# A change to a kernel

A Trainium2 kernel in Tile. Each change is traced through the code before it is run; then its result is given, and at the end why.

## The kernel

This version passes the check below. Parts that the changes do not touch are left out, as marked.

~~~python
import math
from contextlib import ExitStack
import numpy as np
import concourse.bacc as bacc
import concourse.bass as bass
import concourse.bass_utils as bass_utils
import concourse.tile as tile
from concourse import mybir
from concourse._compat import with_exitstack
from concourse.masks import make_identity
F32 = mybir.dt.float32
BF16 = mybir.dt.bfloat16
I32 = mybir.dt.int32
U32 = mybir.dt.uint32
AF = mybir.ActivationFunctionType
OP = mybir.AluOpType
AX = mybir.AxisListType
PSUM = bass.MemoryType.PSUM
DRAM = bass.MemoryType.DRAM
# ... lines 20 to 25 stand in the diff
KD = D // P
CH = 17
G = CH * P
TB = 4
TG = 7
TL = 5
# ... lines 32 to 36 left out
def network(ctx: ExitStack, tc: tile.TileContext, a, out, n_nodes: int, n_edges: int):
    nc = tc.nc
    NT = a["x"].shape[0] // NP
    NE, _, F = a["L0_ffn_W1"].shape
    KF = F // P
    J = n_edges // G
    MAXI = NT * (J + 1)
    IW = -(-MAXI // 512) * 512
    NG = -(-NT // TG)
    blocks = [(t, min(TB, NT - t)) for t in range(0, NT, TB)]
    const = ctx.enter_context(tc.tile_pool(name="const", bufs=1))
    dram = ctx.enter_context(tc.tile_pool(name="dram", bufs=1, space=DRAM))
    held = ctx.enter_context(tc.tile_pool(name="held", bufs=1))
    identf = const.tile([P, P], F32, name="identf")
# ... lines 51 to 54 left out
    nc.gpsimd.iota(iota_i, pattern=[[1, P]], base=0, channel_multiplier=0)
    iota = const.tile([P, P], F32, name="iota")
# ... lines 57 to 60 left out
    nc.gpsimd.iota(base_i, pattern=[[NP, NT]], base=0, channel_multiplier=0)
    tile_base = const.tile([P, NT], F32, name="tile_base")
    nc.vector.tensor_copy(tile_base, base_i)
    ones = const.tile([P, P], F32, name="ones")
    nc.vector.memset(ones, 1.0)
    eps = const.tile([P, 1], F32, name="eps")
    nc.vector.memset(eps, EPS)
    pidx = const.tile([P, 1], F32, name="pidx")
    diag = const.tile([P, P], F32, name="diag")
    nc.vector.scalar_tensor_tensor(
        diag, identf, 1.0, iota, op0=OP.mult, op1=OP.mult, accum_out=pidx
# ... lines 72 to 76 left out
    blank = held.tile([P, D + 2], F32, name="blank")
# ... lines 78 to 92 left out
    def row_to_all(pool, ap, name):
        n = 1
        for s in ap.shape:
            n *= s
        t = pool.tile([P, n], F32, name=name)
        nc.sync.dma_start(t, bass.AP(tensor=ap.tensor, offset=ap.offset, ap=[[0, P], [1, n]]))
        return t
    def edge_ranges():
        CW = -(-n_edges // P)
        with tc.tile_pool(name="rng", bufs=1) as pool, tc.tile_pool(
            name="rng_ps", bufs=2, space=PSUM
        ) as ps:
# ... lines 105 to 118 left out
            col = pool.tile([NT, 16], F32, name="col")
            c = lambda i: col[:, i : i + 1]
            def to_col(i, lhsT, rhs):
                p = ps.tile([P, 512], F32, name="p")
                nc.tensor.matmul(p[:NT, :1], lhsT, rhs, start=True, stop=True)
                nc.vector.tensor_copy(c(i), p[:NT, :1])
                return c(i)
            after = pool.tile([P, P], F32, name="after")
            nc.vector.memset(after, 0.0)
            nc.vector.tensor_copy(after[:, 0 : P - 1], identf[:, 1:P])
            upto = pool.tile([P, P], F32, name="upto")
# ... lines 130 to 211 left out
            it = pool.tile([NT, IW], F32, name="it")
            nc.vector.tensor_copy(it, ii)
            for w in range(0, IW, 512):
                step = pool.tile([NT, 512], F32, name="step", bufs=2)
# ... lines 216 to 228 left out
                to = pool.tile([1, 512], I32, name="to", bufs=2)
# ... lines 230 to 238 left out
        with tc.tile_pool(name="lst", bufs=2) as pool, tc.tile_pool(
            name="lst_ps", bufs=2, space=PSUM
        ) as ps:
# ... lines 242 to 268 left out
                pt = ps.tile([P, 4, P], F32, name="pt")
# ... lines 270 to 291 left out
    def normalize(pool, outs, ins, keep=None):
        n, p = len(ins), ins[0].shape[0]
        mv = keep if keep is not None else pool.tile([P, TB, 2], F32, name="mv")
        for j, x in enumerate(ins):
            st = pool.tile([P, 6], F32, name="st", bufs=4)
            nc.vector.bn_stats(st[:p], x)
            nc.vector.bn_aggr(mv[:p, j, :], st[:p])
        nc.scalar.activation(mv[:p, :n, 1:2], mv[:p, :n, 1:2], AF.Sqrt, bias=eps[:p])
        nc.vector.reciprocal(mv[:p, :n, 1:2], mv[:p, :n, 1:2])
        for j, (o, x) in enumerate(zip(outs, ins)):
            nc.vector.tensor_scalar(
                o, x, mv[:p, j, 0:1], mv[:p, j, 1:2], op0=OP.subtract, op1=OP.mult
            )
    def transpose_to(xT, ps, ins, func=AF.Copy):
        n, q = len(ins), ins[0].shape[0]
        for k in range(KD):
            pt = ps.tile([P, TB, P], F32, name="pt")
            for j, x in enumerate(ins):
                nc.tensor.transpose(pt[:, j, :q], x[:, k * P : (k + 1) * P], identf[:q, :q])
            nc.scalar.activation(
                xT[:, k, : n * q].rearrange("p (j q) -> p j q", q=q), pt[:, :n, :q], func
            )
# ... lines 314 to 323 left out
                    pr = pool.tile([P, D], F32, name="pr", bufs=2)
# ... lines 325 to 329 left out
    def cur_pools(st):
        return dict(
# ... lines 332 to 337 left out
            acc=st.enter_context(tc.tile_pool(name="e_acc", bufs=1, space=PSUM)),
# ... lines 339 to 355 left out
        for h, (lo, hi) in enumerate(parts):
# ... lines 357 to 376 left out
        own = pl["m"].tile([P, CH, P], F32, name="own")
# ... lines 378 to 512 left out
    def gat_edges(H, table, er, er_d, acc, after):
        d = D // H
        w = gat_width(H)
        HW = CH + 2
        HR = H * HW - 2
# ... lines 518 to 520 left out
        with ExitStack() as st:
            one = st.enter_context(tc.tile_pool(name="one", bufs=1))
            zp = st.enter_context(tc.tile_pool(name="z", bufs=4))
            big = st.enter_context(tc.tile_pool(name="big", bufs=2))
            sml = st.enter_context(tc.tile_pool(name="sml", bufs=3))
            ps = st.enter_context(tc.tile_pool(name="ps", bufs=2, space=PSUM))
# ... lines 527 to 564 left out
                s["pq"] = pq = ps.tile([P, 512], F32, name="pq")
                nc.scalar.copy(pq[:, X : X + CH], dl_all[:, t * CH : (t + 1) * CH])
                nc.scalar.copy(pq[:NP, X + CH : X + CH + 1], pidx[:NP])
                own = big.tile([NP, CH * P], BF16, name="own")
# ... lines 569 to 594 left out
            def cast(t):
                S[t]["wt"] = wt = big.tile([P, CH, NP], F32, name="wt")
                if H > 1:
                    nc.scalar.copy(wt, S[t]["oh"])
            def scores(t):
                s = S[t]
                el, er3 = slots[t % SLOTS], s["er3"]
                nc.scalar.copy(
                    el.rearrange("p (h c) -> p c h", h=H)[:, 1 : 1 + CH, :], s["z"][:, :, w : w + H]
                )
                pt = s["pq"][:HR, 0 : 3 * P]
                for i in range(3):
# ... lines 607 to 620 stand in the diff
                nc.vector.tensor_sub(v[:, 0], v[:, 0], v[:, 1])
                s["ex"] = ex = sml.tile([HR, P], F32, name="ex")
                nc.scalar.activation(ex, v[:, 0], AF.Exp)
            def back(t):
                s = S[t]
                nc.tensor.transpose(s["pq"][:, L : L + HR], s["ex"], identf[:HR, :HR])
            def scale(t):
                s = S[t]
                z, wt, pq = s["z"], s["wt"], s["pq"]
# ... lines 630 to 643 left out
            def add_up(t, c0, c1):
                if t < 0:
                    return
                s = S[t]
                if c0 == 0:
                    s["pacc"] = ps.tile([P, 512], F32, name="pacc", bufs=1)
                for c in range(c0, c1):
                    nc.tensor.matmul(
                        s["pacc"][:NP, 0:w], s["wt"][:, c, :], s["z"][:, c, 0:w],
                        start=(c == 0), stop=(c == CH - 1),
                    )
            def end(t):
                s = S[t]
                nc.vector.scalar_tensor_tensor(
                    s["old"], s["pacc"][:NP, 0:w], keep[:NP, t : t + 1], s["old"],
                    op0=OP.mult, op1=OP.add,
# ... lines 660 to 666 stand in the diff
                    S[t]["z"] = fetch(zp, table, w + H, t)
                    prefetch(t)
                far(0)
                near(0)
                far(1)
                for t in range(NT + 2):
                    here = t < NT
                    p = t - 1 if t <= NT else -1
                    if t + 3 < NT:
                        prefetch(t + 3)
                    if here:
# ... lines 678 to 692 stand in the diff
                        far(t + 2)
                    if t + 3 < NT:
                        S[t + 3]["z"] = fetch(zp, table, w + H, t + 3)
                    if 0 <= t - 2:
                        S[t - 2].clear()
    def mean_edges(table, acc, after):
        w = D + 1
        with ExitStack() as st:
            zp = st.enter_context(tc.tile_pool(name="z", bufs=3))
            big = st.enter_context(tc.tile_pool(name="big", bufs=2))
            sml = st.enter_context(tc.tile_pool(name="sml", bufs=3))
            ps = st.enter_context(tc.tile_pool(name="ps", bufs=2, space=PSUM))
# ... lines 705 to 748 left out
    src_all = lists.tile([P, NT * CH], I32, name="src_all")
    dl_all = lists.tile([P, NT * CH], F32, name="dl_all")
    w_all = lists.tile([P, NT * CH], F32, name="w_all")
    m_all = lists.tile([P, NT, 2], F32, name="m_all")
    table1 = dram.tile([NT * NP, gat_width(2) + 2], F32, name="table1")
    table2 = dram.tile([NT * NP, gat_width(1) + 1], F32, name="table2")
# ... lines 755 to 762 stand in the diff
    sums2 = dram.tile([(NT + TL) * NP + P - NP, gat_width(1)], F32, name="sums2")
    sums3 = dram.tile([(NT + TL) * NP + P - NP, D + 1], F32, name="sums3")
    with tc.tile_pool(name="g1w", bufs=1) as wpool, tc.tile_pool(name="g1", bufs=2) as work, tc.tile_pool(
        name="g1p", bufs=2, space=PSUM
    ) as ps:
# ... lines 768 to 770 left out
        for t0, n in blocks:
            xb = work.tile([NP, TB, D], F32, name="xb", bufs=3)
            nc.scalar.dma_start(xb[:, :n, :], x_in[:, t0 : t0 + n, :])
            normalize(work, [xb[:, j, :] for j in range(n)], [xb[:, j, :] for j in range(n)])
            xT = work.tile([P, KD, TB * NP], F32, name="xT")
            transpose_to(xT, ps, [xb[:, j, :] for j in range(n)])
            rows = work.tile([NP, TB, D + 4], F32, name="rows")
# ... lines 778 to 780 left out
                pz = ps.tile([P, 512], F32, name="pz")
# ... lines 782 to 791 left out
            nc.scalar.dma_start(
                table1[t0 * NP : (t0 + n) * NP, :].rearrange("(j p) w -> p j w", p=NP), rows[:, :n, :]
            )
        none = wpool.tile([NT, 2 * P], BF16, name="none")
        nc.vector.memset(none, 0.0)
        for v, k in ((er1_d, 6), (er2_d, 3)):
            nc.sync.dma_start(
                v[:, :, CH:, :].rearrange("t k c e -> t k (c e)"),
                none.unsqueeze(1).to_broadcast([NT, k, 2 * P]),
            )
        for v in (sums1, sums2, sums3):
            nc.sync.dma_start(
                v[NT * NP : (NT + TL) * NP, :].rearrange("(j p) w -> p j w", p=NP),
                blank[:NP, 0 : v.shape[1]].unsqueeze(1).to_broadcast([NP, TL, v.shape[1]]),
            )
            nc.sync.dma_start(v[(NT + TL) * NP :, :], blank[: P - NP, 0 : v.shape[1]])
    gat_general(2, table1, er1, sums1, m_all)
    with tc.tile_pool(name="g2w", bufs=1) as wpool:
        wl = gat_weights(wpool, a["L0_gnn_W2"], a["L0_gnn_al2"], a["L0_gnn_ar2"], 1)
        b1 = row_to_all(wpool, a["L0_gnn_b1"], "b1")
# ... lines 812 to 814 left out
        def after1(t, sums, sml, ps):
            d = D // 2
            v = sums.rearrange("p (h f) -> p h f", h=2)
            rs = sml.tile([NP, 2], F32, name="rs")
# ... lines 819 to 826 left out
            hT = sml.tile([P, KD, NP], F32, name="hT")
            def turn():
                pz = ps.tile([P, 512], F32, name="pz")
                pt = pz[:, 0 : KD * NP].rearrange("p (k q) -> p k q", k=KD)
                for k in range(KD):
                    nc.tensor.transpose(pt[:, k, :], hb[:, k * P : (k + 1) * P], identf[:NP, :NP])
                nc.scalar.activation(hT, pt, AF.Relu)
            def table_rows():
                pz = ps.tile([P, 512], F32, name="pz")
# ... lines 836 to 839 left out
                r = out_rows[t // TL % 2]
                nc.scalar.copy(r[:, t % TL, 1:], pz[:NP, 0 : D + 2])
                if t % TL == TL - 1:
                    t0 = t + 1 - TL
                    to = table2[t0 * NP : (t + 1) * NP, :].rearrange("(j p) w -> p j w", p=NP)
# ... lines 845 to 1093 stand in the diff
    colsum = tail.tile([P, KD, NT], F32, name="colsum")
    with tc.tile_pool(name="f2w", bufs=1) as wpool:
        w1 = wpool.tile([P, KD, D], F32, name="w1")
        w2 = wpool.tile([P, KD, D], F32, name="w2")
        nc.sync.dma_start(w1, a["L1_gnn_W1"].rearrange("(k p) f -> p k f", p=P))
        nc.sync.dma_start(w2, a["L1_gnn_W2"].rearrange("(k p) f -> p k f", p=P))
        b1r = wpool.tile([KD, P], F32, name="b1r")
        nc.sync.dma_start(b1r, a["L1_gnn_b1"].rearrange("(k p) -> k p", p=P))
        b1 = wpool.tile([P, KD], F32, name="b1")
        with tc.tile_pool(name="f2p", bufs=1, space=PSUM) as ps:
            pt = ps.tile([P, P], F32, name="pt")
            nc.tensor.transpose(pt[:, :KD], b1r, identf[:KD, :KD])
            nc.vector.tensor_copy(b1, pt[:, :KD])
        b2 = wpool.tile([1, D], F32, name="b2")
        nc.sync.dma_start(b2, a["L1_gnn_b2"].rearrange("(o d) -> o d", o=1))
        gamma = row_to_all(wpool, a["L1_gnn_gamma"], "gamma")
# ... lines 1110 to 1117 stand in the diff
            def network(sums):
                rs = sml.tile([NP, 1], F32, name="rs")
                nc.vector.tensor_scalar(rs, sums[:, D : D + 1], 1e-6, None, op0=OP.max)
                nc.vector.reciprocal(rs, rs)
                ag = sml.tile([NP, D], F32, name="ag")
                nc.scalar.activation(ag, sums[:, 0:D], AF.Copy, scale=rs)
                pt = ps.tile([P, KD, P], F32, name="pt", bufs=1)
# ... lines 1125 to 1128 left out
                ph = ps.tile([P, KD, P], F32, name="ph", bufs=1)
                hT = sml.tile([P, KD, NP], F32, name="hT")
# ... lines 1131 to 1137 left out
                py = ps.tile([P, 512], F32, name="py", bufs=1)
                nc.tensor.matmul(py[:NP, :D], ones[0:1, :NP], b2, start=True, stop=False)
                for f in range(KD):
                    nc.tensor.matmul(
                        py[:NP, :D], hT[:, f, :], w2[:, f, :], start=False, stop=(f == KD - 1)
                    )
                yb = sml.tile([NP, D], F32, name="yb")
                nc.vector.tensor_add(yb, x4[:, 0:D], py[:NP, :D])
# ... lines 1146 to 1153 stand in the diff
                nc.sync.dma_start(x6_d[rows, :], x6)
            def turn():
                pt = ps.tile([P, KD, P], F32, name="pt", bufs=1)
                for k in range(KD):
                    nc.tensor.transpose(pt[:, k, :NP], x6[:, k * P : (k + 1) * P], identf[:NP, :NP])
                nc.scalar.copy(x6T[:, :, rows], pt[:, :, :NP])
                real = min((t + 1) * NP, n_nodes)
                nc.vector.tensor_reduce(colsum[:, :, t : t + 1], x6T[:, :, t * NP : real], AX.X, OP.add)
# ... lines 1162 to 1164 left out
    with tc.tile_pool(name="f3w", bufs=1) as wpool, tc.tile_pool(name="f3", bufs=2) as work, tc.tile_pool(
        name="f3p", bufs=2, space=PSUM
    ) as ps, tc.tile_pool(name="f3h", bufs=3, space=PSUM) as ps_h:
# ... lines 1168 to 1172 left out
        beta = row_to_all(wpool, a["L1_ffn_beta"], "beta")
# ... lines 1174 to 1176 left out
        py = ps.tile([P, 512], F32, name="py")
# ... lines 1178 to 1192 left out
        nc.vector.tensor_scalar(load, lg, float(n_nodes), None, op0=OP.mult)
# ... lines 1194 to 1202 left out
        top = wpool.tile([1, 8], F32, name="top")
        nc.vector.max(top, lg)
        at = wpool.tile([1, 8], U32, name="at")
        nc.vector.max_index(at, top, lg)
        gate = wpool.tile([1, 2], F32, name="gate")
        nc.vector.tensor_copy(gate, top[:, 0:2])
        softmax(gate, 2, "sm3")
        py = ps.tile([P, 512], F32, name="py")
# ... lines 1211 to 1213 left out
        w1 = wpool.tile([P, 2, KD, F], F32, name="w1")
        w2 = wpool.tile([P, 2, KF, D], F32, name="w2")
        b1 = wpool.tile([P, 2 * KF], F32, name="b1")
        b2 = wpool.tile([1, 2, D], F32, name="b2")
# ... lines 1218 to 1227 left out
            pt = ps.tile([P, 512], F32, name="py")
# ... lines 1229 to 1236 left out
            hT = work.tile([P, 2 * KF, TB * P], F32, name="hT")
            for s in range(2):
                for f in range(KF):
                    ph = ps_h.tile([P, TB * P], F32, name="ph")
# ... lines 1241 to 1247 left out
            yb = work.tile([P, TB, D], F32, name="yb")
# ... lines 1249 to 1254 left out
                py = ps.tile([P, 512], F32, name="py")
# ... lines 1256 to 1275 left out
    src, dst = np.asarray(inputs["src"]), np.asarray(inputs["dst"])
    w = np.asarray(inputs["edge_weight"])
    n, e = x.shape[0], src.shape[0]
    rows = -(-n // NP) * NP
# ... lines 1280 to 1296 left out
~~~

## The check

Each version is built for the chip and then run in the instruction-level simulator with its race detector on. The run must end, and the outputs must be finite and agree with the reference within bounds. A version can fail by a data race, a semaphore race, a deadlock, NaN or inf, wrong values, a read of memory that it has not written, or a refusal by the build. The simulator fills memory that was never written with NaN and refuses most reads of bytes that still belong to an earlier tile. Tile gives a tile its slot at its first write; tiles of one tag take their slots in the order in which the code first writes them, while other ready work may be reordered; a deadlock over slots is found when the kernel is built. The race detector takes semaphore waits and drains, with what follows from them, as order. Queue order serves between TensorE's matmuls and transposes, except in the row-tile case below; on another engine it does not order a compute instruction's write after an earlier compute instruction's read, whatever the distance. It also counts as data races, when nothing orders them, two engines on one PSUM bank and 32-partition quadrant, reads included; two matmuls from different row tiles of one tiling mode into one bank and quadrant; and two Pool instructions in which different Q7 cores both read or both write the same 16 partitions, the cores being counted from each operand's start partition. A wait on an engine's compute instruction covers its earlier compute instructions. Most reads of SBUF or PSUM bytes last written under another tensor's name are refused, padding included.

## Change 1, to the kernel above

~~~diff
--- before.py
+++ after.py
@@ -20,6 +20,7 @@
 SP = mybir.EngineType.SP
 DVE = mybir.EngineType.DVE
 PE = mybir.EngineType.PE
+ACT = mybir.EngineType.Activation
 P = 128
 NP = 125
 D = 256
@@ -607,14 +608,14 @@
                     nc.tensor.transpose(pt[:, i * P : (i + 1) * P], el[:, i : i + HR], identf)
                 E = sml.tile([HR, P], F32, name="E")
                 nc.vector.tensor_reduce(E, er3.rearrange("r i e -> r e i"), AX.X, OP.add)
-                f = sml.tile([HR, 3 * P], F32, name="f")
+                f = sml.tile([HR, 3 * P], F32, name="f", bufs=2)
                 nc.vector.tensor_tensor_scan(f, s["mask"][:, 0 : 3 * P], pt, -BIG, op0=OP.add, op1=OP.max)
-                g = sml.tile([HR, 2 * P], F32, name="g")
+                g = sml.tile([HR, 2 * P], F32, name="g", bufs=2)
                 nc.vector.tensor_tensor_scan(
                     g[:, ::-1], s["mask"][:, 3 * P : P : -1], f[:, 3 * P - 1 : P - 1 : -1], -BIG,
                     op0=OP.add, op1=OP.max,
                 )
-                v = sml.tile([HR, 2, P], F32, name="v")
+                v = sml.tile([HR, 2, P], F32, name="v", bufs=2)
                 nc.vector.tensor_add(v[:, 0], pt[:, P : 2 * P], E)
                 nc.vector.tensor_add(v[:, 1], g[:, 0:P], E)
                 nc.vector.scalar_tensor_tensor(v, v, SLOPE, v, op0=OP.mult, op1=OP.max)
@@ -660,7 +661,7 @@
                 )
                 s["after"] = after(t, s["old"], sml, ps)
             def step(t, i):
-                if 0 <= t < NT:
+                if 0 <= t < NT and S[t]["after"][i]:
                     S[t]["after"][i]()
             with tc.manual_schedule():
                 for t in range(3):
@@ -678,15 +679,20 @@
                         cast(t)
                         scores(t)
                     step(t - 2, 0)
-                    add_up(p, 0, 9)
+                    add_up(p, 0, 4)
+                    step(t - 2, 1)
+                    add_up(p, 4, 8)
                     if here:
                         back(t)
-                    step(t - 2, 1)
-                    add_up(p, 9, CH)
+                    step(t - 2, 2)
+                    add_up(p, 8, 12)
                     if t + 1 < NT:
                         near(t + 1)
+                    step(t - 2, 3)
+                    add_up(p, 12, CH)
                     if here:
                         scale(t)
+                    step(t - 2, 4)
                     if 0 <= p:
                         end(p)
                     if t + 2 < NT:
@@ -755,8 +761,7 @@
     table3 = dram.tile([NT * NP, D + 1], F32, name="table3")
     er1_d = dram.tile([NT, 6, CH + 2, P], BF16, name="er1_d")
     er2_d = dram.tile([NT, 3, CH + 2, P], BF16, name="er2_d")
-    x2_d = dram.tile([NT * NP, D], F32, name="x2_d")
-    x3_d = dram.tile([NT * NP, D], F32, name="x3_d")
+    x2_d = dram.tile([NT * NP + P - NP, D], F32, name="x2_d")
     x5_d = dram.tile([NT * NP, D], F32, name="x5_d")
     x6_d = dram.tile([NT * NP, D], F32, name="x6_d")
     sums1 = dram.tile([(NT + TL) * NP + P - NP, gat_width(2)], F32, name="sums1")
@@ -845,249 +850,299 @@
                     for q in (slice(0, 112), slice(112, NP)):
                         nc.sync.dma_start(to[q], r[q, :, 0 : D + 2])
                     nc.scalar.copy(er2[:NP, t0 : t + 1, :], r[:, :, D + 2 :])
-            return turn, table_rows
+            return turn, None, table_rows, None, None
         gat_edges(2, table1, er1, er1_d, sums1, after1)
     gat_general(1, table2, er2, sums2, m_all)
-    with tc.tile_pool(name="g3w", bufs=1) as wpool:
+    N = NT * NP
+    EC = -(-N // P) + 1
+    NC = 512
+    MB = 2 * N // P + NE
+    assert NE * EC + NE <= NC and MB <= P
+    xn_d = dram.tile([N, D], F32, name="xn_d")
+    y_d = dram.tile([2 * N + NC * P, D], F32, name="y_d")
+    mix = tc.alloc_tile_pool(name="mix", bufs=1, side="right")
+    free = mix.tile([P, NE], F32, name="free")
+    nc.vector.tensor_scalar(free, iota[:, :NE], float(EC * P), None, op0=OP.mult)
+    with tc.tile_pool(name="g3w", bufs=1) as wpool, tc.tile_pool(name="g3p", bufs=1, space=PSUM) as ps_l:
         gb2 = row_to_all(wpool, a["L0_gnn_b2"], "gb2")
-        xbs = []
+        wg = wpool.tile([P, KD, NE], F32, name="wg")
+        nc.sync.dma_start(wg, a["L0_ffn_Wg"].rearrange("(k p) e -> p k e", p=P))
+        bg = wpool.tile([1, NE], F32, name="bg")
+        nc.sync.dma_start(bg, a["L0_ffn_bg"].rearrange("(o e) -> o e", o=1))
+        less = wpool.tile([P, P], F32, name="less")
+        nc.vector.tensor_scalar(less, iota, pidx, None, op0=OP.is_gt)
+        col_i = wpool.tile([P, NE * EC], I32, name="col_i")
+        nc.gpsimd.iota(col_i, pattern=[[P, NE * EC]], base=0, channel_multiplier=0)
+        col_f = wpool.tile([P, NE * EC], F32, name="col_f")
+        nc.vector.tensor_copy(col_f, col_i)
+        node_i = wpool.tile([P, 2, NT], I32, name="node_i")
+        nc.gpsimd.iota(node_i, pattern=[[N, 2], [NP, NT]], base=1, channel_multiplier=1)
+        node = wpool.tile([P, 2, NT], F32, name="node")
+        nc.vector.tensor_copy(node, node_i)
+        listed = ps_l.tile([P, 512], F32, name="listed")
+        batch = {}
         def after2(t, sums, sml, ps):
             if t % TL == 0:
                 xb = sml.tile([NP, TL, D], F32, name="xb", bufs=2)
                 nc.sync.dma_start(xb, x_in[:, t : t + TL, :])
                 nc.vector.tensor_add(xb, xb, gb2[:NP].unsqueeze(1).to_broadcast([NP, TL, D]))
-                xbs.append(xb)
-            xs = xbs[t // TL]
-            xb = xs[:, t % TL, :]
+                batch[t // TL] = xb, sml.tile([NP, TL, D], F32, name="xn", bufs=2)
+            xs, xns = batch[t // TL]
+            x2, xn = xs[:, t % TL, :], xns[:, t % TL, :]
             rs = sml.tile([NP, 1], F32, name="rs")
             nc.vector.tensor_scalar(rs, sums[:, 0:1], 1e-30, None, op0=OP.max)
             nc.vector.reciprocal(rs, rs)
+            xT = sml.tile([P, KD, NP], F32, name="xT", bufs=2)
+            pick = sml.tile([NP, 3, NE], F32, name="pick", bufs=2)
+            low = sml.tile([NP, 2, P], F32, name="low", bufs=2)
+            high = sml.tile([NP, 2, NE * EC], F32, name="high", bufs=1)
+            pz = []
             def add():
-                nc.vector.scalar_tensor_tensor(xb, sums[:, 1:], rs, xb, op0=OP.mult, op1=OP.add)
+                nc.vector.scalar_tensor_tensor(x2, sums[:, 1:], rs, x2, op0=OP.mult, op1=OP.add)
+                st = sml.tile([NP, 6], F32, name="st", bufs=2)
+                mv = sml.tile([NP, 2], F32, name="mv", bufs=2)
+                nc.vector.bn_stats(st, x2)
+                nc.vector.bn_aggr(mv, st)
+                nc.scalar.activation(mv[:, 1:2], mv[:, 1:2], AF.Sqrt, bias=eps[:NP])
+                nc.vector.reciprocal(mv[:, 1:2], mv[:, 1:2])
+                nc.vector.tensor_scalar(xn, x2, mv[:, 0:1], mv[:, 1:2], op0=OP.subtract, op1=OP.mult)
                 if t % TL == TL - 1:
-                    to = x2_d[(t + 1 - TL) * NP : (t + 1) * NP, :].rearrange("(j p) d -> p j d", p=NP)
-                    for q in (slice(0, 112), slice(112, NP)):
-                        nc.sync.dma_start(to[q], xs[q])
-            return add, lambda: None
+                    rows = slice((t + 1 - TL) * NP, (t + 1) * NP)
+                    for to, v in ((x2_d, xs), (xn_d, xns)):
+                        to = to[rows, :].rearrange("(j p) d -> p j d", p=NP)
+                        for q in (slice(0, 112), slice(112, NP)):
+                            nc.sync.dma_start(to[q], v[q])
+            def turn():
+                pz.append(ps.tile([P, 512], F32, name="pz", bufs=1))
+                pt = pz[0][:, 0 : KD * NP].rearrange("p (k q) -> p k q", k=KD)
+                for k in range(KD):
+                    nc.tensor.transpose(pt[:, k, :], xn[:, k * P : (k + 1) * P], identf[:NP, :NP])
+                nc.scalar.copy(xT, pt)
+            def gate():
+                pg = pz[0][:NP, 256 : 256 + NE]
+                for k in range(KD):
+                    nc.tensor.matmul(pg, xT[:, k, :], wg[:, k, :], start=(k == 0), stop=False)
+                nc.tensor.matmul(pg, ones[0:1, :NP], bg, start=False, stop=True)
+                gs = sml.tile([NP, NE], F32, name="gs", bufs=2)
+                nc.scalar.copy(gs, pg)
+                top = sml.tile([NP, 8], F32, name="top", bufs=2)
+                nc.vector.max(top, gs)
+                at = sml.tile([NP, 8], U32, name="at", bufs=2)
+                nc.vector.max_index(at, top, gs)
+                e2 = sml.tile([NP, 2], F32, name="e2", bufs=2)
+                nc.vector.tensor_copy(e2, at[:, 0:2])
+                nc.vector.tensor_tensor(
+                    pick[:, 0:2, :], iota[:NP, :NE].unsqueeze(1).to_broadcast([NP, 2, NE]),
+                    e2.unsqueeze(2).to_broadcast([NP, 2, NE]), OP.is_equal,
+                )
+                nc.vector.tensor_add(pick[:, 2, :], pick[:, 0, :], pick[:, 1, :])
+            def rank():
+                pr = pz[0][:, 272 : 272 + 2 * NE]
+                nc.tensor.matmul(pr[:NP, 0:NE], less[:NP, :NP], pick[:, 2, :], start=True, stop=True)
+                nc.tensor.matmul(pr[:, NE:], ones[:NP, :], pick[:, 2, :], start=True, stop=True)
+                at_row = sml.tile([NP, NE], F32, name="at_row", bufs=2)
+                nc.vector.tensor_add(at_row, free[:NP], pr[:NP, 0:NE])
+                pos = sml.tile([NP, 2], F32, name="pos", bufs=2)
+                for s in range(2):
+                    nc.vector.scalar_tensor_tensor(
+                        pick[:, s, :], pick[:, s, :], 1.0, at_row, op0=OP.mult, op1=OP.mult,
+                        accum_out=pos[:, s : s + 1],
+                    )
+                nc.vector.tensor_add(free, free, pr[:, NE:])
+                within = sml.tile([NP, 2], I32, name="within", bufs=2)
+                nc.vector.tensor_copy(within, pos)
+                nc.vector.tensor_single_scalar(within, within, P - 1, OP.bitwise_and)
+                nc.vector.tensor_sub(pos, pos, within)
+                nc.vector.tensor_tensor(
+                    low, iota[:NP].unsqueeze(1).to_broadcast([NP, 2, P]),
+                    within.unsqueeze(2).to_broadcast([NP, 2, P]), OP.is_equal,
+                )
+                for s in range(2):
+                    nc.vector.tensor_scalar(
+                        high[:, s, :], col_f[:NP], pos[:, s : s + 1], node[:NP, s, t : t + 1],
+                        op0=OP.is_equal, op1=OP.mult,
+                    )
+            def enter():
+                for s in range(2):
+                    nc.tensor.matmul(
+                        listed[:, 0 : NE * EC], low[:, s, :], high[:, s, :],
+                        start=(t + s == 0), stop=(t + s == NT),
+                    )
+            return add, turn, gate, rank, enter
         gat_edges(1, table2, er2, er2_d, sums2, after2)
-    CAP = NT * NP + P
-    MB = 2 * NT * NP // P + NE
-    xs_d = dram.tile([NE * CAP + NE * P, D], F32, name="xs_d")
-    ys_d = dram.tile([MB * P, D], F32, name="ys_d")
-    place = held.tile([NP, NT, 2], I32, name="place")
-    expert = held.tile([NP, NT, 2], F32, name="expert")
-    result = held.tile([NP, NT, 2], I32, name="result")
-    blk_e = held.tile([1, P], I32, name="blk_e")
-    blk_row = held.tile([1, P], I32, name="blk_row")
-    def unordered(inst, group):
-        tc.declare_no_dep(inst.ins, group=group, reason="they write different rows")
-        tc.add_to_no_dep_group(group, inst.ins)
-    with tc.tile_pool(name="f1w", bufs=1) as wpool:
+        found = mix.tile([P, NC], F32, name="found")
+        nc.vector.memset(found[:, NE * EC :], 0.0)
+        nc.vector.tensor_copy(found[:, 0 : NE * EC], listed[:, 0 : NE * EC])
+    with tc.tile_pool(name="f1w", bufs=1) as wpool, tc.tile_pool(name="f1x", bufs=3) as work, tc.tile_pool(
+        name="f1p", bufs=2, space=PSUM
+    ) as ps:
         w1 = wpool.tile([P, NE, KD, F], F32, name="w1")
         w2 = wpool.tile([P, NE, KF, D], F32, name="w2")
         for e in range(NE):
             nc.sync.dma_start(w1[:, e], a["L0_ffn_W1"][e].rearrange("(k p) f -> p k f", p=P))
-            nc.sync.dma_start(w2[:, e], a["L0_ffn_W2"][e].rearrange("(k p) f -> p k f", p=P))
-        with tc.tile_pool(name="f1a", bufs=1) as cpool, tc.tile_pool(name="f1", bufs=2) as work, tc.tile_pool(
-            name="f1p", bufs=2, space=PSUM
-        ) as ps:
-            wg = cpool.tile([P, KD, NE], F32, name="wg")
-            nc.sync.dma_start(wg, a["L0_ffn_Wg"].rearrange("(k p) e -> p k e", p=P))
-            bg = cpool.tile([1, NE], F32, name="bg")
-            nc.sync.dma_start(bg, a["L0_ffn_bg"].rearrange("(o e) -> o e", o=1))
-            less = cpool.tile([P, P], F32, name="less")
-            nc.vector.tensor_scalar(less, iota, pidx, None, op0=OP.is_gt)
-            upto = cpool.tile([P, P], F32, name="upto")
-            nc.vector.tensor_scalar(upto, iota, pidx, None, op0=OP.is_ge)
-            after = cpool.tile([P, P], F32, name="after")
-            nc.vector.memset(after, 0.0)
-            nc.vector.tensor_copy(after[:, 0 : P - 1], identf[:, 1:P])
-            free = cpool.tile([P, NE], F32, name="free")
-            nc.vector.tensor_scalar(free, iota[:, :NE], float(CAP), None, op0=OP.mult)
-            zero = cpool.tile([P, D], F32, name="zero")
-            nc.vector.memset(zero, 0.0)
-            for e in range(NE):
-                i = nc.sync.dma_start(xs_d[NE * CAP + e * P : NE * CAP + (e + 1) * P, :], zero)
-                unordered(i, "xs")
-            for t0, n in blocks:
-                xn = work.tile([NP, TB, D], F32, name="xn", bufs=3)
-                nc.sync.dma_start(
-                    xn[:, :n, :], x2_d[t0 * NP : (t0 + n) * NP, :].rearrange("(j p) d -> p j d", p=NP)
-                )
-                xs = [xn[:, j, :] for j in range(n)]
-                normalize(work, xs, xs)
-                xT = work.tile([P, KD, TB * NP], F32, name="xT")
-                transpose_to(xT, ps, [xn[:, j, :] for j in range(n)])
-                for j in range(n):
-                    pg = ps.tile([P, 512], F32, name="py")
-                    for k in range(KD):
-                        nc.tensor.matmul(
-                            pg[:NP, :NE], xT[:, k, j * NP : (j + 1) * NP], wg[:, k, :], start=(k == 0), stop=False
-                        )
-                    nc.tensor.matmul(pg[:NP, :NE], ones[0:1, :NP], bg, start=False, stop=True)
-                    gs = work.tile([NP, NE], F32, name="gs")
-                    nc.vector.tensor_copy(gs, pg[:NP, :NE])
-                    top = work.tile([NP, 8], F32, name="top")
-                    nc.vector.max(top, gs)
-                    at = work.tile([NP, 8], U32, name="at")
-                    nc.vector.max_index(at, top, gs)
-                    nc.vector.tensor_copy(expert[:, t0 + j, :], at[:, 0:2])
-                    pick = work.tile([NP, 3, NE], F32, name="pick")
-                    for s in range(2):
-                        nc.vector.tensor_scalar(
-                            pick[:, s, :], iota[:NP, :NE], expert[:, t0 + j, s : s + 1], None, op0=OP.is_equal
-                        )
-                    nc.vector.tensor_add(pick[:, 2, :], pick[:, 0, :], pick[:, 1, :])
-                    pr = ps.tile([P, 2, NE], F32, name="pr")
-                    nc.tensor.matmul(pr[:NP, 0, :], less[:NP, :NP], pick[:, 2, :], start=True, stop=True)
-                    nc.tensor.matmul(pr[:, 1, :], ones[:NP, :], pick[:, 2, :], start=True, stop=True)
-                    at_row = work.tile([NP, NE], F32, name="at_row")
-                    nc.vector.tensor_add(at_row, free[:NP], pr[:NP, 0, :])
-                    pos = work.tile([NP, 2], F32, name="pos")
-                    for s in range(2):
-                        nc.vector.scalar_tensor_tensor(
-                            pick[:, s, :], pick[:, s, :], 1.0, at_row, op0=OP.mult, op1=OP.mult,
-                            accum_out=pos[:, s : s + 1],
-                        )
-                    nc.vector.tensor_copy(place[:, t0 + j, :], pos)
-                    nc.vector.tensor_add(free, free, pr[:, 1, :])
-                    for s in range(2):
-                        i = nc.gpsimd.indirect_dma_start(
-                            out=xs_d[:, :],
-                            out_offset=bass.IndirectOffsetOnAxis(ap=place[:, t0 + j, s : s + 1], axis=0),
-                            in_=xn[:, j, :], in_offset=None,
-                        )
-                        unordered(i, "xs")
-            fi = cpool.tile([1, NE], I32, name="fi")
-            nc.vector.tensor_copy(fi, free[0:1, :])
-            for e in range(NE):
-                r = nc.values_load(fi[0:1, e : e + 1], engines=[SP], min_val=0, max_val=NE * CAP,
-                                   skip_runtime_bounds_check_because="it counts rows")
-                i = nc.sync.dma_start(xs_d[bass.ds(r, P), :], zero)
-                unordered(i, "xs")
-            col = cpool.tile([NE, 8], F32, name="col")
-            c = lambda i: col[:, i : i + 1]
-            def to_col(i, lhsT, rhs):
-                p = ps.tile([P, 512], F32, name="py")
-                nc.tensor.matmul(p[:NE, :1], lhsT, rhs, start=True, stop=True)
-                nc.vector.tensor_copy(c(i), p[:NE, :1])
-                return c(i)
-            to_col(0, free, identf[:, 0:1])
-            nc.vector.tensor_scalar(c(1), pidx[:NE], float(CAP), None, op0=OP.mult)
-            nc.vector.tensor_sub(c(0), c(0), c(1))
-            JB = -(-NT * NP // P)
-            jr_i = cpool.tile([NE, JB], I32, name="jr_i")
-            nc.gpsimd.iota(jr_i, pattern=[[P, JB]], base=0, channel_multiplier=0)
-            jr = cpool.tile([NE, JB], F32, name="jr")
-            nc.vector.tensor_copy(jr, jr_i)
-            nc.vector.tensor_scalar(
-                jr, jr, c(0), None, op0=OP.is_lt, op1=OP.add, accum_out=c(2)
-            )
-            to_col(3, upto[:NE, :NE], c(2))
-            nc.vector.tensor_sub(c(4), c(3), c(2))
-            nc.vector.scalar_tensor_tensor(c(4), c(4), -float(P), c(1), op0=OP.mult, op1=OP.add)
+            nc.scalar.dma_start(w2[:, e], a["L0_ffn_W2"][e].rearrange("(k p) f -> p k f", p=P))
+        b1r = wpool.tile([NE * KF, P], F32, name="b1r")
+        nc.sync.dma_start(b1r, a["L0_ffn_b1"].rearrange("e (k p) -> (e k) p", p=P))
+        b2 = row_to_all(wpool, a["L0_ffn_b2"], "b2").rearrange("p (e f) -> p e f", e=NE)
+        pt = ps.tile([P, 512], F32, name="py")
+        nc.tensor.transpose(pt[:, : NE * KF], b1r, identf[: NE * KF, : NE * KF])
+        b1 = wpool.tile([P, NE, KF], F32, name="b1")
+        nc.scalar.copy(b1.rearrange("p e k -> p (e k)"), pt[:, : NE * KF])
+        own_i = wpool.tile([P, NC], I32, name="own_i")
+        nc.gpsimd.iota(own_i, pattern=[[P, NC]], base=2 * N + 1, channel_multiplier=1)
+        own = wpool.tile([P, NC], F32, name="own")
+        nc.vector.tensor_copy(own, own_i)
+        lone = wpool.tile([P, NC], F32, name="lone")
+        nc.vector.tensor_scalar(lone, found, 0.5, None, op0=OP.is_lt)
+        rows = wpool.tile([P, NC, 2], I32, name="rows")
+        nc.vector.tensor_mul(own, own, lone)
+        nc.vector.scalar_tensor_tensor(rows[:, :, 1], found, -1.0, own, op0=OP.add, op1=OP.add)
+        nc.vector.tensor_scalar(lone, found, N + 0.5, float(N), op0=OP.is_gt, op1=OP.mult)
+        nc.vector.tensor_sub(found, found, lone)
+        nc.vector.tensor_scalar(rows[:, :, 0], found, -1.0, 0.0, op0=OP.add, op1=OP.max)
+        upto = wpool.tile([P, P], F32, name="upto")
+        nc.vector.tensor_scalar(upto, iota, pidx, None, op0=OP.is_ge)
+        after = wpool.tile([P, P], F32, name="after")
+        nc.vector.memset(after, 0.0)
+        nc.vector.tensor_copy(after[:, 0 : P - 1], identf[:, 1:P])
+        col = wpool.tile([NE, 8], F32, name="col")
+        c = lambda i: col[:, i : i + 1]
+        def to_col(i, lhsT, rhs):
             p = ps.tile([P, 512], F32, name="py")
-            nc.tensor.matmul(
-                p[:, :NE], c(4).to_broadcast([NE, P]), identf[:NE, :NE], start=True, stop=True
-            )
-            back = cpool.tile([P, NE], F32, name="back")
-            nc.vector.tensor_copy(back, p[:, :NE])
-            yrow = cpool.tile([NP, NT, 2], F32, name="yrow")
-            nc.vector.tensor_copy(yrow, place)
-            less_e = cpool.tile([NP, NT, 2], F32, name="less_e")
-            for e in range(NE):
-                nc.vector.tensor_scalar(
-                    less_e, expert, float(e), back[:NP, e : e + 1], op0=OP.is_equal, op1=OP.mult
-                )
-                nc.vector.tensor_sub(yrow, yrow, less_e)
-            nc.vector.tensor_copy(result, yrow)
-            to_col(5, after[:NE, :NE], c(4))
-            nc.vector.tensor_scalar(
-                c(6), c(3), -float(P), float(NE * CAP), op0=OP.mult, op1=OP.add
-            )
-            nc.vector.scalar_tensor_tensor(
-                c(5), c(6), identf[:NE, NE - 1 : NE], c(5), op0=OP.mult, op1=OP.add
-            )
-            nc.vector.tensor_sub(c(5), c(5), c(4))
-            step = cpool.tile([NE, P], F32, name="step")
-            nc.vector.tensor_scalar(step, iota[:NE, :], c(3), None, op0=OP.is_ge)
-            p = ps.tile([P, 512], F32, name="py")
-            nc.tensor.matmul(p[:1, :P], ones[:NE, 0:1], step, start=True, stop=True)
-            nc.vector.tensor_scalar(blk_e, p[:1, :P], float(NE - 1), None, op0=OP.min)
-            p = ps.tile([P, 512], F32, name="py")
-            nc.tensor.matmul(p[:1, :P], c(5), step, start=True, stop=True)
-            rf = cpool.tile([1, P], F32, name="rf")
-            nc.vector.scalar_tensor_tensor(
-                rf, iota[0:1, :], float(P), p[:1, :P], op0=OP.mult, op1=OP.add
-            )
-            nc.vector.tensor_copy(blk_row, rf)
-        with tc.tile_pool(name="f1b", bufs=1) as cpool, tc.tile_pool(name="f1x", bufs=3) as work, tc.tile_pool(
-            name="f1bp", bufs=2, space=PSUM
-        ) as ps:
-            b1 = row_to_all(cpool, a["L0_ffn_b1"], "b1").rearrange("p (e f) -> p e f", e=NE)
-            b2 = row_to_all(cpool, a["L0_ffn_b2"], "b2").rearrange("p (e f) -> p e f", e=NE)
-            for b in range(MB):
-                r = nc.values_load(blk_row[0:1, b : b + 1], engines=[SP], min_val=0, max_val=NE * (CAP + P) - P,
-                                   skip_runtime_bounds_check_because="it counts rows")
-                e = nc.values_load(blk_e[0:1, b : b + 1], engines=[PE, DVE], min_val=0, max_val=NE - 1,
-                                   skip_runtime_bounds_check_because="it is clamped")
-                one = bass.ds(e, 1)
-                xs = work.tile([P, D], F32, name="xs", bufs=6)
-                nc.sync.dma_start(xs, xs_d[bass.ds(r, P), :])
-                pt = ps.tile([P, KD, P], F32, name="pt")
-                for k in range(KD):
-                    nc.tensor.transpose(pt[:, k, :], xs[:, k * P : (k + 1) * P], identf)
-                xT = work.tile([P, KD, P], F32, name="xT")
-                nc.vector.tensor_copy(xT, pt)
-                ph = ps.tile([P, F], F32, name="ph")
+            nc.tensor.matmul(p[:NE, :1], lhsT, rhs, start=True, stop=True)
+            nc.vector.tensor_copy(c(i), p[:NE, :1])
+            return c(i)
+        to_col(0, free, identf[:, 0:1])
+        nc.vector.tensor_scalar(c(1), pidx[:NE], float(EC * P), None, op0=OP.mult)
+        nc.vector.tensor_sub(c(0), c(0), c(1))
+        jr_i = wpool.tile([NE, EC], I32, name="jr_i")
+        nc.gpsimd.iota(jr_i, pattern=[[P, EC]], base=0, channel_multiplier=0)
+        jr = wpool.tile([NE, EC], F32, name="jr")
+        nc.vector.tensor_copy(jr, jr_i)
+        nc.vector.tensor_scalar(
+            jr, jr, c(0), None, op0=OP.is_lt, op1=OP.add, accum_out=c(2)
+        )
+        to_col(3, upto[:NE, :NE], c(2))
+        nc.vector.tensor_scalar(c(1), pidx[:NE], float(EC), None, op0=OP.mult)
+        nc.vector.tensor_sub(c(4), c(2), c(3))
+        nc.vector.tensor_add(c(4), c(4), c(1))
+        to_col(5, after[:NE, :NE], c(4))
+        nc.vector.tensor_scalar(c(6), c(3), -1.0, float(NE * EC), op0=OP.mult, op1=OP.add)
+        nc.vector.scalar_tensor_tensor(
+            c(5), c(6), identf[:NE, NE - 1 : NE], c(5), op0=OP.mult, op1=OP.add
+        )
+        nc.vector.tensor_sub(c(5), c(5), c(4))
+        step = wpool.tile([NE, P], F32, name="step")
+        nc.vector.tensor_scalar(step, iota[:NE, :], c(3), None, op0=OP.is_ge)
+        p = ps.tile([P, 512], F32, name="py")
+        nc.tensor.matmul(p[:1, :P], ones[:NE, 0:1], step, start=True, stop=True)
+        blk_e = wpool.tile([1, P], I32, name="blk_e")
+        nc.vector.tensor_scalar(blk_e, p[:1, :P], float(NE - 1), None, op0=OP.min)
+        p = ps.tile([P, 512], F32, name="py")
+        nc.tensor.matmul(p[:1, :P], c(5), step, start=True, stop=True)
+        blk_c = wpool.tile([1, P], I32, name="blk_c")
+        nc.vector.tensor_add(blk_c, iota[0:1, :], p[:1, :P])
+        V = [dict() for _ in range(MB)]
+        def collect(b):
+            if b >= MB:
+                return
+            v = V[b]
+            at = nc.values_load(blk_c[0:1, b : b + 1], engines=[DVE], min_val=0, max_val=NC - 1,
+                                skip_runtime_bounds_check_because="it counts columns")
+            v["rows"] = r = work.tile([P, 2], I32, name="r", bufs=8)
+            nc.vector.tensor_copy(r, rows[:, bass.ds(at, 1), :].rearrange("p o k -> p (o k)"))
+            v["x"] = x = work.tile([P, D], F32, name="x", bufs=6)
+            nc.gpsimd.indirect_dma_start(
+                out=x, out_offset=None, in_=xn_d[:, :],
+                in_offset=bass.IndirectOffsetOnAxis(ap=r[:, 0:1], axis=0),
+            )
+        def turn(b):
+            if b >= MB:
+                return
+            v = V[b]
+            pt = ps.tile([P, KD, P], F32, name="pt")
+            for k in range(KD):
+                nc.tensor.transpose(pt[:, k, :], v["x"][:, k * P : (k + 1) * P], identf)
+            v["xT"] = xT = work.tile([P, KD, P], F32, name="xT")
+            nc.vector.tensor_copy(xT, pt)
+            e = nc.values_load(blk_e[0:1, b : b + 1], engines=[PE, ACT, DVE], min_val=0, max_val=NE - 1,
+                               skip_runtime_bounds_check_because="it is clamped")
+            v["one"] = one = bass.ds(e, 1)
+            v["w"] = w = work.tile([P, KD, F], F32, name="w")
+            nc.vector.tensor_copy(w, w1[:, one].rearrange("p o k f -> p (o k) f"))
+        def first(b):
+            v = V[b]
+            one = v["one"]
+            ph = ps.tile([P, KF, P], F32, name="ph")
+            v["hT"] = hT = work.tile([P, KF, P], F32, name="hT")
+            for f in range(KF):
                 for k in range(KD):
                     nc.tensor.matmul(
-                        ph, xT[:, k, :], w1[:, one, k, :].rearrange("p o f -> p (o f)"),
-                        start=(k == 0), stop=(k == KD - 1),
+                        ph[:, f, :], v["w"][:, k, f * P : (f + 1) * P],
+                        v["xT"][:, k, :], start=(k == 0), stop=(k == KD - 1),
                     )
-                h = work.tile([P, F], F32, name="h")
-                nc.vector.tensor_add(h, ph, b1[:, one, :].rearrange("p o f -> p (o f)"))
-                nc.scalar.activation(h, h, AF.Gelu)
-                pq = ps.tile([P, KF, P], F32, name="pq")
-                for f in range(KF):
-                    nc.tensor.transpose(pq[:, f, :], h[:, f * P : (f + 1) * P], identf)
-                hT = work.tile([P, KF, P], F32, name="hT")
-                nc.scalar.copy(hT, pq)
-                py = ps.tile([P, 512], F32, name="py")
-                for f in range(KF):
-                    nc.tensor.matmul(
-                        py[:, :D], hT[:, f, :], w2[:, one, f, :].rearrange("p o f -> p (o f)"),
-                        start=(f == 0), stop=(f == KF - 1),
-                    )
-                y = work.tile([P, D], F32, name="y", bufs=4)
-                nc.vector.tensor_add(y, py[:, :D], b2[:, one, :].rearrange("p o f -> p (o f)"))
-                nc.sync.dma_start(ys_d[b * P : (b + 1) * P, :], y)
+                nc.scalar.activation(
+                    hT[:, f, :], ph[:, f, :], AF.Gelu, bias=b1[:, one, f : f + 1].rearrange("p o f -> p (o f)")
+                )
+        def second(b):
+            if b < 0:
+                return
+            v = V[b]
+            py = ps.tile([P, 512], F32, name="py")
+            for f in range(KF):
+                nc.tensor.matmul(
+                    py[:, :D], v["hT"][:, f, :], w2[:, v["one"], f, :].rearrange("p o f -> p (o f)"),
+                    start=(f == 0), stop=(f == KF - 1),
+                )
+            y = work.tile([P, D], F32, name="y", bufs=4)
+            nc.vector.tensor_add(y, py[:, :D], b2[:, v["one"], :].rearrange("p o f -> p (o f)"))
+            i = nc.gpsimd.indirect_dma_start(
+                out=y_d[:, :], out_offset=bass.IndirectOffsetOnAxis(ap=v["rows"][:, 1:2], axis=0),
+                in_=y, in_offset=None,
+            )
+            tc.declare_no_dep(i.ins, group="y", reason="they write different rows")
+            tc.add_to_no_dep_group("y", i.ins)
+            v.clear()
+        for b in range(4):
+            collect(b)
+        turn(0)
+        for b in range(MB + 1):
+            collect(b + 4)
+            turn(b + 1)
+            if b < MB:
+                first(b)
+            second(b - 1)
+    mix.release()
+    mv3 = held.tile([NP, NT, 2], F32, name="mv3")
     with tc.tile_pool(name="f1c", bufs=2) as work:
-        for t0, n in blocks:
-            yg = work.tile([NP, TB, 2, D], F32, name="yg", bufs=3)
-            for j in range(n):
-                for s in range(2):
-                    nc.gpsimd.indirect_dma_start(
-                        out=yg[:, j, s, :], out_offset=None, in_=ys_d[:, :],
-                        in_offset=bass.IndirectOffsetOnAxis(ap=result[:, t0 + j, s : s + 1], axis=0),
-                    )
-            x2 = work.tile([NP, TB, D], F32, name="x2", bufs=3)
-            nc.sync.dma_start(
-                x2[:, :n, :], x2_d[t0 * NP : (t0 + n) * NP, :].rearrange("(j p) d -> p j d", p=NP)
-            )
-            x3 = [yg[:, j, 0, :] for j in range(n)]
-            for j in range(n):
-                nc.vector.tensor_add(x3[j], yg[:, j, 0, :], yg[:, j, 1, :])
-                nc.vector.tensor_add(x3[j], x3[j], x2[:, j, :])
-            nc.sync.dma_start(
-                x3_d[t0 * NP : (t0 + n) * NP, :].rearrange("(j p) w -> p j w", p=NP), yg[:, :n, 0, :]
-            )
-            rows = work.tile([NP, TB, D + 1], F32, name="rows")
+        for t0 in range(0, NT, TL):
+            lo, hi = t0 * NP, (t0 + TL) * NP
+            v = []
+            for name, src, r0 in (("x2", x2_d, lo), ("ya", y_d, lo), ("yb", y_d, N + lo)):
+                v.append(work.tile([P, TL, D], F32, name=name, bufs=3))
+                nc.sync.dma_start(
+                    v[-1], bass.AP(tensor=src.tensor, offset=src.offset + r0 * D, ap=[[D, P], [NP * D, TL], [1, D]])
+                )
+            x3, ya, yb = (t[:NP] for t in v)
+            nc.vector.tensor_add(x3, x3, ya)
+            nc.vector.tensor_add(x3, x3, yb)
+            rows = work.tile([NP, TL, D + 1], F32, name="rows")
             nc.vector.memset(rows[:, :, D : D + 1], 1.0)
-            normalize(work, [rows[:, j, 0:D] for j in range(n)], x3)
-            nc.sync.dma_start(
-                table3[t0 * NP : (t0 + n) * NP, :].rearrange("(j p) w -> p j w", p=NP), rows[:, :n, :]
-            )
+            mv = mv3[:, t0 : t0 + TL, :]
+            st = work.tile([NP, TL, 6], F32, name="st")
+            for j in range(TL):
+                nc.vector.bn_stats(st[:, j, :], x3[:, j, :])
+                nc.vector.bn_aggr(mv[:, j, :], st[:, j, :])
+            rstd = work.tile([NP, TL, 1], F32, name="rstd")
+            nc.scalar.activation(mv[:, :, 1:2], mv[:, :, 1:2], AF.Sqrt, bias=eps[:NP])
+            nc.vector.reciprocal(rstd, mv[:, :, 1:2])
+            for j in range(TL):
+                nc.vector.tensor_scalar(
+                    rows[:, j, 0:D], x3[:, j, :], mv[:, j, 0:1], rstd[:, j, :], op0=OP.subtract, op1=OP.mult
+                )
+            to = table3[lo:hi, :].rearrange("(j p) w -> p j w", p=NP)
+            for q in (slice(0, 112), slice(112, NP)):
+                nc.sync.dma_start(to[q], rows[q])
     mean_general(table3, sums3)
     tail = ctx.enter_context(tc.tile_pool(name="tail", bufs=1))
     x6T = tail.tile([P, KD, NT * NP], F32, name="x6T")
@@ -1110,8 +1165,6 @@
         beta = row_to_all(wpool, a["L1_gnn_beta"], "beta")
         def after3(t, sml, ps):
             rows = slice(t * NP, (t + 1) * NP)
-            x3 = sml.tile([NP, D], F32, name="x3")
-            nc.sync.dma_start(x3, x3_d[rows, :])
             x4 = sml.tile([NP, D + 1], F32, name="x4")
             nc.sync.dma_start(x4, table3[rows, :])
             x6 = sml.tile([NP, D], F32, name="x6")
@@ -1146,8 +1199,10 @@
                 mv = sml.tile([NP, 1, 2], F32, name="mv1")
                 normalize(sml, [yb], [yb], keep=mv)
                 nc.vector.tensor_mul(yb, yb, gamma[:NP])
-                nc.vector.tensor_add(yb, yb, beta[:NP])
-                nc.vector.tensor_add(yb, yb, x3)
+                nc.vector.scalar_tensor_tensor(yb, yb, mv3[:, t, 0:1], beta[:NP], op0=OP.add, op1=OP.add)
+                nc.vector.scalar_tensor_tensor(
+                    yb, x4[:, 0:D], mv3[:, t, 1:2], yb, op0=OP.mult, op1=OP.add
+                )
                 nc.sync.dma_start(x5_d[rows, :], yb)
                 mv = sml.tile([NP, 1, 2], F32, name="mv2")
                 normalize(sml, [x6], [yb], keep=mv)
~~~

### Trace

1. Hunks in order.
- `ACT` named.
- `f`, `g`, `v` get `bufs=2`.
- `step` skips `None`.
- The schedule has five steps; `add_up` is split 0-4-8-12-17.
- `x2_d` grows by `P - NP` = 3 rows; `x3_d` is removed.
- `after1` returns five entries. `after2` takes over routing (PSUM `pz`, `listed`; SBUF `xn`, `low`, `high`; DRAM `xn_d`). The expert stage gathers from `xn_d` and scatters into `y_d`. `f1c` loads 128 partitions from `x2_d` and `y_d` and fills `mv3`.
- The `x3` load leaves `after3`.
- The residual is rebuilt from `x4` and `mv3`.

2. Schedule. `f`, `g`, `v` are written and read inside one `scores(t)`, so two slots suffice. The `add_up` ranges cover c = 0..16 once, with `start` at 0 and `stop` at 16. `end(p)` sets `S[p]["after"]` on trip p+1. Its five steps run on trip p+2, before `S[t - 2].clear()`. On the last trip, t = NT+1, the steps of tile NT-1 run. `after1` keeps `turn` before `table_rows`.

3. Asserts. NT, NE and F come from inputs that are not printed. The passing code sliced `blk_row[0:1, b : b + 1]` of width 128 for the same MB, so MB ≤ 128 holds. With NE = 8 that gives N ≤ 7680, EC ≤ 61 and `NE * EC + NE` ≤ 496, within 512. The numbers below use NE = 8, NT = 60: N = 7500, EC = 60, MB = 125.

4. PSUM during the second `gat_edges`. Does it fit? `after1` uses `pz` at the pool's two slots. `after2` uses one `pz` plus `listed`, again two banks beside `pq` and `pacc`. Other tags lie in lines left out. Inside `pz`, `pt` is columns 0..249, `pg` 256..263 and `pr` 272..287.
The engines follow a data chain: transposes, ScalarE `xT`, `pg` matmuls that read `xT`, ScalarE `gs`, VectorE `pick`, `pr` matmuls that read `pick`, VectorE reads. The second `start=True` in `rank` clears the bank's bits, not its data, as the Trainium skill (PSUM — Partial Sum Buffer) states. Both `pr` groups are single matmuls, so nothing is lost. The one `pz` slot is released after `rank(t)`, a trip before the next `turn`.

5. `listed`. `start=(t + s == 0)` holds only at t=0, s=0. `stop=(t + s == NT)` holds only at t=NT-1, s=1. The first matmul writes all 480 columns on 128 partitions and the rest add. No other tile shares the bank. `high` has one slot, written in `rank(t)` and read in `enter(t)` on the same trip. `pos` stays under 8·60·128 = 61440, below 2^24. `within = pos & 127` picks the partition, and `pos - within` matches `col_f` = 128·c. Each position is used once because the matmul with `less` ranks the nodes within a tile and `free` advances by the tile's counts. `found` is written in both parts, `[:, 0:480]` and `[:, 480:]`.

6. Row indices. `node` = 1 + p + s·N + 125·t runs over 1..2N. A filled entry gives `rows[..,1]` = found - 1 in 0..2N-1, and `rows[..,0]` is the node row in 0..N-1. An empty entry gives 2N + p + 128·c, at most 2N + 65535, inside `y_d`, with gather row 0. `xn_d` is fully written by `add` in batches of five tiles.
For `blk_c`, c(4) of expert 0 is 0 and the steps telescope, so block b of expert e maps to column e·EC + (b - first block of e). Spare blocks map to 480 + (b - total). With total ≥ 118 and b ≤ 124 that is at most 486. Columns are distinct, so scatter rows are unique, as the `"y"` no-dependency group requires.

7. Expert pipeline. At trip b the live `r` tiles are b-1..b+4, six of eight slots. `x` holds b+1..b+4, four of six. `w`, `xT` and `hT` hold two of three. PSUM is `py`, `pt`, `ph` at two slots each, six banks if F = 512. In `first`, group f ends before group f+1 starts, so cleared bits harm nothing, and the ScalarE read and the next matmul lie in one tile whose same-bank pairs Tile serializes. The stationary operand is the static copy `w`. The ScalarE bias at a register-held offset is new; the Trainium skill does not say whether it builds, so this stays open.

8. The `f1c` loads: `ap=[[D, P], [NP * D, TL], [1, D]]` at row `r0`. Partition p of block j reads row r0 + 125·j + p, with p up to 127. A repeating source is allowed by the Trainium skill (DMA: Bandwidth & Descriptors).
First trip: rows 0..627 of `x2_d`, all written. A middle trip, t0 = 30: rows 3750..4377, written. Last trip, t0 = 55: the top row is 6875 + 500 + 127 = 7502 = N+2. That is in bounds only through the three added rows.
Who writes `x2_d` rows N..N+2? The only writer is `add`, with `rows = slice((t + 1 - TL) * NP, (t + 1) * NP)`, which ends at N. The tail fill `nc.sync.dma_start(v[(NT + TL) * NP :, :], blank[: P - NP, ...])` runs `for v in (sums1, sums2, sums3)`, and the diff does not add `x2_d`. These rows did not exist before the change, so no untouched line was aimed at them. The last `x2` load reads 3 × 1024 bytes that were never written.

9. The same load on `y_d`. `ya` on the last trip reaches N+2, which the s=1 scatter writes. `yb` reaches 2N+2. Rows 2N..2N+2 are written only when partitions 0..2 of column 0 are empty, meaning expert 0 got at most that many nodes. Otherwise those entries scatter to node rows, and the three rows stay unwritten. This is a second such read on the same trip, issued after the `x2` load.

10. Do these bytes reach arithmetic? `x3, ya, yb = (t[:NP] for t in v)` drops partitions 125..127, so the NaN fill goes no further than the loaded tiles. The outputs are untouched, but the DMA itself reads the unwritten rows.

11. Residual. `mv3[..,0]` is the mean and `mv3[..,1]` keeps sqrt(var+eps), because the reciprocal goes to `rstd`. `x4·sd + mean` equals x3, and the two new instructions add mean, `beta` and `x4·sd` to `yb`. All operands start at partition 0. `mv3` lives in `held` and is written for every t before `after3`.

12. Weighing. Routing, slots and the residual close on printed lines. Open at build time are the register-offset bias and, during `gat_edges`, the bank count and the SBUF total, which cannot be formed; none shows a fault. The read of `x2_d` rows N..N+2 in step 8 happens on every schedule and for every input, ahead of the data-dependent `y_d` read. It may be reported as NaN in transit, or be tolerated since the values are dropped. The forecast is a failure by a read of never-written memory on the last `f1c` trip.

Verdict before the run: it reads memory that it has not written, or goes out of bounds (chance of passing: 27 in 100).

### Result

The version produced NaN or inf.

~~~text
NonfiniteError: x2_d_119 has 768 nan elements, 0.46875%
~~~

## Trying a fix

Step 8 found it: the 768 NaN of `x2_d` are 3 rows times `D` = 256, and 0.46875% puts them in 163840 = 128 · 5 · 256 elements, the last `x2` load. Rows N..N+2 need a finite fill. Step 9's `y_d` tail needs one too.

~~~diff
--- before.py
+++ after.py
@@ -861,4 +861,6 @@
     xn_d = dram.tile([N, D], F32, name="xn_d")
     y_d = dram.tile([2 * N + NC * P, D], F32, name="y_d")
+    for v, lo in ((x2_d, N), (y_d, 2 * N)):
+        nc.sync.dma_start(v[lo : lo + P - NP, :], blank[: P - NP, 0:D])
     mix = tc.alloc_tile_pool(name="mix", bufs=1, side="right")
     free = mix.tile([P, NE], F32, name="free")
~~~

Both tails hold finite rows from `blank`, which already fills the tails of the `sums` tensors, before any `f1c` load. The 128-partition loads stay as they are, and no SBUF is added. The `y_d` fill is outside group "y", so the first scatter should wait for it and later ones follow on the same queue. The risks left are that ordering beside the group, and a fault in the residual or the last stages. Chance of passing: 84 in 100.

The patched version passed the check.

The run confirms that the written tails end the NaN report and that the whole version passes; it was not run on a chip. The patch ends the unwritten reads and keeps the 128-partition loads; since the rows read there are dropped, it quiets the check and leaves the outputs as they were. It gives up only that the first `y_d` scatter likely waits for a three-row fill. Both fills ran together, so the need for the `y_d` one rests on the code. Nothing else printed needs mending.

## Why change 1 failed

The deciding rule comes from the message: the NaN fill read from DRAM is reported even when nothing uses it. A tensor padded to keep a wider load in bounds therefore also needs a writer for its padding.

Before the change, the printed loads of `x2_d` used `p=NP` and stopped at row N−1, where the writes stopped too.

The code settles that only the checker objects: the read is in bounds, and `t[:NP]` drops partitions 125..127 before any arithmetic, so the fills change no output.

The trace in hindsight. Step 8 decided it.

Step 12's "data-dependent `y_d` read" is false, as is step 9's hint that all three rows can be written. Row 2N needs partition 0 of column 0 empty, so expert 0 has no nodes; it then has no block and `blk_c` skips column 0. Row 2N therefore stays unwritten by the scatters for every input; only 2N+1 and 2N+2 depend on the data. The patched version fills all three.

The results settle three doubts: the NaN is reported although dropped, the register-offset bias builds, and SBUF fits.

Step 3 guessed NE = 8 and NT = 60, step 7 guessed F = 512, and step 4's bank count rested on left-out lines.

To carry over. When a DMA load is widened over a DRAM tensor that is padded to keep it in bounds, compute the top row of the last trip and find the writer of each padding row. Repeat this for every tensor that the same access pattern reads.
